# A change to a kernel

A Trainium2 kernel in raw Bass. Each change is traced through the code before it is run; then its result is given, and at the end why.

## The inputs

From the reference program:

~~~python
kernel_name = 'mk_seq_preln_d1_jaxref_r8_d2fe36'
~~~

The reference program's inputs, by name, type and shape:

~~~text
L0_attn_x: float32 [32, 256, 128]
L0_attn_norm_weight: float32 [128]
L0_attn_w_qkv: float32 [3072, 128]
L0_attn_w_out: float32 [128, 1024]
L0_attn_persist_mem: float32 [16, 4, 64]
L0_ffn_wf: float32 [128, 128]
L0_ffn_uf: float32 [128, 128]
L0_ffn_bf: float32 [128]
L0_ffn_wi: float32 [128, 128]
L0_ffn_ui: float32 [128, 128]
L0_ffn_bi: float32 [128]
L0_ffn_wc: float32 [128, 128]
L0_ffn_uc: float32 [128, 128]
L0_ffn_bc: float32 [128]
L0_ffn_wo: float32 [128, 128]
L0_ffn_uo: float32 [128, 128]
L0_ffn_bo: float32 [128]
L0_ffn_in_c: float32 [128]
~~~

## The kernel

This version passes the check below. Parts that the changes do not touch are left out, as marked.

~~~python
import concourse.bass as bass
from concourse import mybir
from contextlib import ExitStack
NB, NT, D = 32, 256, 128
NH, DH, NPM = 16, 64, 4
DI = NH * DH
P = 128
NPAIR = NH // 2
QT = NT // P
NKEY = NT + NPM
NK2 = NKEY - 2 * P
KPAD = 3 * P
# ... lines 13 to 17 left out
WS = 64.0
# ... lines 19 to 21 left out
GATES = 3
# ... lines 23 to 30 left out
def wait(eng, sem, count):
    if isinstance(count, int) and count <= 0:
        return
    eng.wait_ge(sem, count)
def build(nc, x, x_last, w_qkv_t, w_out_t, norm_w, pm_k, pm_v, ffn_w, ffn_b, bo_row, consts, out):
    f32, f16, bf16 = mybir.dt.float32, mybir.dt.float16, mybir.dt.bfloat16
# ... lines 37 to 41 left out
    with ctx:
        def sb(name, shape, dt):
            return ctx.enter_context(nc.sbuf_tensor(name, shape, dt))
        def sem(name):
            return ctx.enter_context(nc.semaphore(name))
        x_sb = sb("x_sb", [P, NB, QT * D], f32)
# ... lines 48 to 51 left out
        pre = sb("pre", [P, NB, QT * D], f32)
# ... lines 53 to 62 left out
        cos = sb("cos", [P, 2 * NT], f32)
        sin = sb("sin", [P, 2 * NT], f32)
        ident_f = sb("ident_f", [P, P], f32)
        ident_b = sb("ident_b", [P, P], bf16)
        ident_h = sb("ident_h", [P, P], f16)
        mask_q = sb("mask_q", [P, SW0], bf16)
        mask_k2 = sb("mask_k2", [P, NT - Q2], bf16)
        sel_pair = sb("sel_pair", [P, NPAIR, P], f16)
        sel_pm = sb("sel_pm", [96, P], f16)
        pm_parts = sb("pm_parts", [96, DI], f16)
        ones_sum = sb("ones_sum", [P, 4, 32], f32)
        bias_raw = sb("bias_raw", [P, 4], f32)
        bias_half = sb("bias_half", [P, 2], f32)
        nw = sb("nw", [P, 1], f32)
        bo_sb = sb("bo_sb", [1, D], f32)
        bo_one = sb("bo_one", [1, P], f32)
        pmk_raw = sb("pmk_raw", [P, NPAIR * NPM], f32)
# ... lines 80 to 84 left out
        sh_u = sb("sh_u", [P, QT + 1], f32)
        sh_r1 = sb("sh_r1", [P, QT + 1], f32)
        sh_r2 = sb("sh_r2", [P, QT + 1], f32)
        sh_r = sb("sh_r", [P, QT + 1], f32)
        expo = sb("expo", [P, QT + 1], f32)
# ... lines 90 to 97 stand in the diff
        k2 = sb("k2", [P, NH, KPAD], f16)
        v_sb = sb("v_sb", [P, 2, DI], f32)
        v2_sb = sb("v2_sb", [P, DI], f32)
        nmax = sb("nmax", [P, QT, 2, 64], f16)
        prob = sb("prob", [P, 4, 2, SCOL], f32)
        raw = sb("raw", [P, NPAIR, NT], f32)
# ... lines 104 to 110 stand in the diff
        sx_c = sb("sx_c", [P, QT], f32)
        sx_mean = sb("sx_mean", [P, QT], f32)
        sx_r = sb("sx_r", [P, QT], f32)
        xn = sb("xn", [P, QT * D], f32)
        xt_hi = sb("xt_hi", [P, NT], f16)
        xt_lo = sb("xt_lo", [P, NT], f16)
        th = sb("th", [P, GATES, NT], f32)
# ... lines 118 to 120 left out
        c_hi = sb("c_hi", [P, NT], f16)
        c_lo = sb("c_lo", [P, NT], f16)
        cf = sb("cf", [P, QT * D], f32)
        v2_dram = nc.dram_tensor("v2_scratch", [P, DI], f32, kind="Internal").ap()
        bank = [ctx.enter_context(nc.psum_tensor(f"bank{i}", [P, 512], f32)) for i in range(8)]
        ps_proj = [bank[0], bank[1]]
        ps_st = [bank[2], bank[3]]
        ps_sm = bank[4]
        ps_pv = bank[5]
        ps_sum = bank[6]
        ps_misc = bank[7]
        S = {n: sem(n) for n in (
            "ld_x0 ld_x1 ld_x2 ld_x3 ld_w ld_c ld_small ld_wo ld_pm ld_end "
# ... lines 134 to 144 stand in the diff
        ld_x = [S[f"ld_x{i}"] for i in range(nchunk)]
        x_d = x.rearrange("b (q p) d -> p b q d", p=P)
        out_d = out.rearrange("b (q p) d -> p b q d", p=P)
        def at3(t, b):
            return t[:, b, :] if isinstance(b, int) else t[:, bass.ds(b, 1), :].rearrange("p o n -> p (o n)")
        def at3s(t, b, lo, hi):
            return t[:, b, lo:hi] if isinstance(b, int) else t[:, bass.ds(b, 1), lo:hi].rearrange("p o n -> p (o n)")
        def iterations(eng, body):
            for j in (0, 1, 2):
                body(j, True, True, j >= 1, j >= 2)
            with eng.Fori(3, NB - 1) as j:
                body(j, True, True, True, True)
            body(NB - 1, False, True, True, True)
            body(NB, False, False, True, True)
            body(NB + 1, False, False, False, True)
        OWN = (slice(0, 64), slice(64, 128))
        block = ctx.enter_context(nc.Block())
        @block.sync
        def _(sp):
            sp.dma_start(x_end[:, :], x_last).then_inc(S["ld_end"], 16)
            for i in range(nchunk):
                sp.dma_start(x_sb[:, i * xb:(i + 1) * xb, :].rearrange("p b (q d) -> p b q d", q=QT),
                             x_d[:, i * xb:(i + 1) * xb, :, :]).then_inc(ld_x[i], 16)
            sp.dma_start(v_sb[0:NPM, 0, :], pm_v).then_inc(S["ld_pm"], 16)
# ... lines 169 to 187 left out
        def _(pool):
            G = nc.gpsimd
            G.memset(expo[:, :], -0.5).then_inc(S["casts_pool"], 1)
            G.memset(v2_sb[:, :], 0.0).then_inc(S["casts_pool"], 1)
            G.memset(nmax[:, :, :, :], 0.0).then_inc(S["casts_pool"], 1)
            G.memset(k2[:, :, :], 0.0).then_inc(S["casts_pool"], 1)
            G.memset(pm_parts[:, :], 0.0).then_inc(S["casts_pool"], 1)
            G.memset(h_hi[:, 0:NPM], 0.0).then_inc(S["casts_pool"], 1)
            G.memset(h_lo[:, 0:NPM], 0.0).then_inc(S["casts_pool"], 1)
            G.memset(bo_one[:, :], WS).then_inc(S["casts_pool"], 1)
            G.memset(eps[:, :], EPS_LN).then_inc(S["casts_pool"], 1)
            G.memset(eps_rms[:, :], EPS_RMS).then_inc(S["casts_pool"], 1)
            def factors(n, count, base):
# ... lines 201 to 203 left out
                def link(ins):
                    k[0] = k[0] + 1
                    ins.then_inc(S["pool_h"], 1)
                    pool.wait_ge(S["pool_h"], k[0])
                link(G.tensor_tensor(u, v, eps[:, 0:n], ALU.add))
                link(G.tensor_tensor(r1, u, expo[:, 0:n], ALU.pow))
                link(G.tensor_tensor(u, r1, r1, ALU.mult))
                link(G.tensor_tensor(u, u, v, ALU.mult))
                link(G.tensor_tensor(u, u, eps_rms[:, 0:n], ALU.add))
                link(G.tensor_tensor(r2, u, expo[:, 0:n], ALU.pow))
                G.tensor_tensor(sh_r[:, 0:n], r1, r2, ALU.mult).then_inc(S["h_rstd"], 1)
# ... lines 215 to 226 stand in the diff
                        c0 = prob[:, s % 4, :, 0:P]
                        c1 = prob[:, s % 4, :, NT:NT + P]
                        G.affine_select(out=c0, in_=c0, compare_op=ALU.is_ge, fill=0.0, base=NPM,
# ... lines 230 to 247 stand in the diff
            A = nc.scalar
            act.dma_start(w_raw, w_qkv_t).then_inc(S["ld_w"], 16)
            act.dma_start(c_raw, consts).then_inc(S["ld_c"], 16)
            act.dma_start(f_raw, ffn_w).then_inc(S["ld_small"], 16)
            act.dma_start(bias_raw[:, :], ffn_b).then_inc(S["ld_small"], 16)
# ... lines 253 to 256 left out
            A.activation(w_hi[:, :], w_raw, ACT.Copy, scale=WS).then_inc(S["casts_act"], 1)
            act.wait_ge(S["ld_small"], 80)
            fr = f_raw.rearrange("p (g n) -> p g n", g=8)
            A.activation(f_hi[:, 0:4, :], fr[:, 0:4, :], ACT.Copy, scale=WS).then_inc(S["casts_act"], 1)
            A.activation(f_hi[:, 4:8, :], fr[:, 4:8, :], ACT.Copy, scale=WS / 2).then_inc(S["casts_act"], 1)
            A.activation(bias_half[:, :], bias_raw[:, 0:2], ACT.Copy, scale=0.5).then_inc(S["casts_act"], 1)
# ... lines 263 to 265 left out
            A.copy(cos[:, :], const("cos")).then_inc(S["casts_act"], 1)
            A.copy(sin[:, :], const("sin")).then_inc(S["casts_act"], 1)
            A.copy(ident_f[:, :], const("ident")).then_inc(S["casts_act"], 1)
            A.copy(ident_b[:, :], const("ident")).then_inc(S["casts_act"], 1)
            A.copy(mask_q[:, :], const("mask_q")).then_inc(S["casts_act"], 1)
            A.copy(mask_k2[:, :], const("mask_k2")).then_inc(S["casts_act"], 1)
            A.copy(sel_pair[:, :, :].rearrange("p c n -> p (c n)"), const("sel_pair")).then_inc(S["casts_act"], 1)
            A.copy(sel_pm[:, :], const("sel_pm")[0:96, :]).then_inc(S["casts_act"], 1)
            A.copy(ident_h[:, :], const("ident")).then_inc(S["casts_act"], 1)
            A.copy(qk1[:, :, NT:NT + KPAD], const("sel_shift").unsqueeze(2).to_broadcast([P, NH, KPAD])).then_inc(S["casts_act"], 1)
            A.copy(ones_sum[:, :, :].rearrange("p c n -> p (c n)"), const("ones_sum")).then_inc(S["casts_act"], 1)
            def h_high(count, read=0):
                act.wait_ge(S["h_tr"], count)
                wait(act, S["v_ready"], read)
                A.activation(h_hi[:, NPM:NKEY], ps_st[0][:, 0:NT], ACT.Copy, scale=nw[:, :]).then_inc(S["h_hi_done"], 1)
            act.wait_ge(S["end_tr"], 1)
            A.activation(h_end[:, 0, :], ps_sum[:, 0:P], ACT.Copy, scale=nw[:, :]).then_inc(S["end_hi"], 1)
            h_high(1)
            for u in range(2):
                act.wait_ge(S["v2_ready"], u + 1)
                A.activation(raw[:, 2 * u:2 * u + 2, :].rearrange("p c n -> p (c n)"), bank[6 + u][:, :], ACT.Copy,
                             scale=1.0 / WS).then_inc(S["v2_copied"], 1)
            def hi(j, s):
                act.wait_ge(S["rope_sum"], NPAIR * j + s + 1)
                wait(act, S["st_ready"], NH * (j - 1) + 2 * s + 2)
                if isinstance(j, int) and j == 0 and s == 0:
                    act.wait_ge(S["casts_pool"], 4)
# ... lines 293 to 307 stand in the diff
                act.wait_ge(S["st_ready"], NH * bj + h + 1)
                if h % 2 == 0:
                    wait(act, S["sum_ready"], 4 * bj + (s - 4) // 2 + 1)
                A.activation(prob[:, s % 4, h % 2, :], ps_st[h % 2][:, 0:SCOL], ACT.Exp).then_inc(S["exp_done"], 1)
            def raw_copy(bj, s):
                act.wait_ge(S["pv_ready"], NPAIR * bj + s + 1)
                if s == 0:
                    wait(act, S["y_ready"], bj)
                if isinstance(bj, int) and bj == 0 and s == 0:
                    act.wait_ge(S["v2_stored"], 16)
                A.activation(raw[:, s, :], ps_pv[:, 0:NT], ACT.Copy, scale=1.0 / RS).then_inc(S["raw_done"], 1)
            def body(j, h, a, b, c):
                bj, cj = j - 1, j - 2
# ... lines 321 to 363 stand in the diff
            iterations(nc.scalar, body)
            act.wait_ge(S["cf_ready"], 1)
            A.copy(cf[:, :], ps_misc[:, 0:NT]).then_inc(S["cf_done"], 1)
            for g in range(8):
                act.wait_ge(S["fin_sum"], g + 1)
                v = pre[:, 4 * g:4 * g + 4, :]
                A.activation(v, v, ACT.Tanh, scale=1.0 / WS).then_inc(S["fin_tanh"], 1)
        @block.vector
        def _(dve):
            V = nc.vector
            chain = [0]
            def link(ins):
                chain[0] += 1
                ins.then_inc(S["dve_pro"], 1)
                dve.wait_ge(S["dve_pro"], chain[0])
            dve.wait_ge(S["casts_act"], 1)
            V.scalar_tensor_tensor(w_lo[:, :], w_raw, WS, w_hi[:, :], ALU.mult, ALU.subtract).then_inc(S["casts_dve"], 1)
            dve.wait_ge(S["casts_act"], 3)
            fr = f_raw.rearrange("p (g n) -> p g n", g=8)
            V.scalar_tensor_tensor(f_lo[:, 0:4, :], fr[:, 0:4, :], WS, f_hi[:, 0:4, :], ALU.mult,
                                   ALU.subtract).then_inc(S["casts_dve"], 1)
            V.scalar_tensor_tensor(f_lo[:, 4:8, :], fr[:, 4:8, :], WS / 2, f_hi[:, 4:8, :], ALU.mult,
                                   ALU.subtract).then_inc(S["casts_dve"], 1)
# ... lines 387 to 408 left out
            def moments(src, diff, tmp, mean, var, lnk):
                lnk(V.tensor_tensor(diff, src[:, :, 1], src[:, :, 4], ALU.subtract))
                lnk(V.tensor_tensor(mean, src[:, :, 1], src[:, :, 4], ALU.add))
                lnk(V.tensor_tensor(tmp, src[:, :, 2], src[:, :, 5], ALU.add))
                lnk(V.scalar_tensor_tensor(diff, diff, 0.25, diff, ALU.mult, ALU.mult))
                lnk(V.tensor_scalar(mean, mean, 0.5, None, ALU.mult))
                return V.scalar_tensor_tensor(var, tmp, 1.0 / D, diff, ALU.mult, ALU.add)
# ... lines 416 to 418 left out
            def h_low(count):
                dve.wait_ge(S["h_hi_done"], count)
                V.scalar_tensor_tensor(h_lo[:, NPM:NKEY], ps_st[0][:, 0:NT], nw[:, :], h_hi[:, NPM:NKEY],
                                       ALU.mult, ALU.subtract).then_inc(S["h_lo_done"], 1)
# ... lines 423 to 427 left out
            moments(sh[:, :, :], sh_diff[:, :], sh_tmp[:, :], sh_mean[:, :], sh_var[:, :], link).then_inc(S["h_stats"], 1)
            dve.wait_ge(S["h_rstd"], 1)
            normalise(QT, x_end[:, :])
            for q in range(QT):
                last = normalise(q, x_sb[:, 0, q * D:(q + 1) * D])
            last.then_inc(S["h_xn"], 1)
            dve.wait_ge(S["end_hi"], 1)
            V.scalar_tensor_tensor(h_end[:, 1, :], ps_sum[:, 0:P], nw[:, :], h_end[:, 0, :],
                                   ALU.mult, ALU.subtract).then_inc(S["end_done"], 1)
            h_low(1)
            for i in range(1, nchunk):
                dve.wait_ge(ld_x[i], 16)
            def body(j, h, a, b, c):
                bj, cj = j - 1, j - 2
                kh, kb, kc = [0], [0], [0]
                def link_h(ins):
                    kh[0] += 1
                    ins.then_inc(S["dve_h"], 1)
                    dve.wait_ge(S["dve_h"], DVE_H * j + kh[0])
                def link_b(ins):
                    kb[0] += 1
                    ins.then_inc(S["dve_b"], 1)
                    dve.wait_ge(S["dve_b"], DVE_B * bj + kb[0])
                def link_c(ins):
# ... lines 452 to 463 stand in the diff
                    dve.wait_ge(S["sm_ready"], NH * j + h + 1)
                    if h == 0:
                        wait(dve, S["nmax_tr"], j)
                        if isinstance(j, int) and j == 0:
                            dve.wait_ge(S["casts_pool"], 3)
# ... lines 469 to 509 stand in the diff
                        link_c(V.scalar_tensor_tensor(c2[:, :], ga[:, :], 0.5, gb[:, :], ALU.mult, ALU.add))
# ... lines 511 to 549 stand in the diff
            iterations(nc.vector, body)
            dve.wait_ge(S["cf_done"], 1)
            def fin_add(g):
                v = pre[:, 4 * g:4 * g + 4, :]
                V.tensor_tensor(v, v, cf[:, :].unsqueeze(1).to_broadcast([P, 4, QT * D]), ALU.add).then_inc(S["fin_sum"], 1)
            def fin_res(g):
                dve.wait_ge(S["fin_tanh"], g + 1)
# ... lines 557 to 563 stand in the diff
                fin_res(g - 1)
            fin_res(7)
        @block.tensor
        def _(pe):
            T = nc.tensor
            pe.wait_ge(S["casts_act"], 15)
            def transpose_x(j):
                pe.wait_ge(S["h_xn"], j + 1)
                for q in range(QT):
                    last = T.transpose(ps_st[0][:, q * P:(q + 1) * P], xn0[:, q * D:(q + 1) * D], ident_f[:, :])
                last.then_inc(S["h_tr"], 1)
            pe.wait_ge(S["h_xn"], 1)
            T.transpose(ps_sum[:, 0:P], xn0[:, QT * D:(QT + 1) * D], ident_f[:, :]).then_inc(S["end_tr"], 1)
# ... lines 577 to 581 left out
            H, W, FW = (h_hi, h_lo), (w_hi, w_lo), (f_hi, f_lo)
            for u in range(2):
                for i, (p, q) in enumerate(SPLIT):
                    last = T.matmul(bank[6 + u][:, :], h_end[:, p, :], W[q][:, 2 * DI + u * 512:2 * DI + u * 512 + 512],
                                    start=(i == 0), stop=(i == 2))
                last.then_inc(S["v2_ready"], 1)
            pe.wait_ge(S["v2_copied"], 2)
            pe.wait_ge(S["ld_wo"], 16)
            def project(j, s):
# ... lines 591 to 596 left out
                for u in range(2):
                    col = u * DI + s * P
                    for i, (p, q) in enumerate(SPLIT):
                        last = T.matmul(ps_proj[s % 2][:, u * NT:(u + 1) * NT], W[q][:, col:col + P],
                                        H[p][:, NPM:NKEY], start=(i == 0), stop=(i == 2))
                last.then_inc(S["qk_proj"], 1)
            def values(j, ns):
                for n in ns:
                    if n < 2:
                        pe.wait_ge(S["qk_read"], NPAIR * j + 7 + n)
                    else:
                        pe.wait_ge(S["v_done"], 4 * j + n - 1)
                    kc, col = n // 2, 2 * DI + (n % 2) * 512
                    for i, (p, q) in enumerate(SPLIT):
                        last = T.matmul(ps_proj[n % 2][:, :], H[p][:, kc * P:kc * P + P], W[q][:, col:col + 512],
                                        start=(i == 0), stop=(i == 2 and kc == 1))
                    if kc == 0:
                        last = T.matmul(ps_proj[n % 2][:, :], sel_pm[:, :], pm_parts[:, (n % 2) * 512:(n % 2) * 512 + 512],
                                        start=False, stop=True)
                    last.then_inc(S["v_ready"], 1)
            def scores_for_max(j, h):
                s, e = h // 2, h % 2
                if e == 0:
                    pe.wait_ge(S["hi_done"], NPAIR * j + s + 1)
                wait(pe, S["max_done"], NH * j + h)
                for q, c0, n in ((0, 0, SW0), (1, SW0, NKEY)):
                    T.matmul(ps_sm[:, c0:c0 + n], qk1[OWN[e], h, q * P:(q + 1) * P], qk1[OWN[e], h, NT:NT + n],
                             start=True, stop=False)
                    last = T.matmul(ps_sm[:, c0 + n - SW0:c0 + n], ident_b[:, :], mask_q[:, :], start=False, stop=True)
# ... lines 626 to 641 stand in the diff
                ps = ps_st[e]
                for kc, q0, c0 in CHUNKS:
                    o = ps[:, c0:c0 + NT - q0]
                    T.matmul(o, qk1[:, h, NT + kc * P:NT + (kc + 1) * P], qk1[:, h, q0:NT], start=True, stop=False)
                    T.matmul(o, k2[:, h, kc * P:(kc + 1) * P], q2[:, h, q0:NT], start=False, stop=(kc < 2))
                last = T.matmul(o, ident_b[:, :], mask_k2[:, :], start=False, stop=True)
                last.then_inc(S["st_ready"], 1)
            def attend(bj, s):
                pe.wait_ge(S["causal_done"], NPAIR * bj + s + 1)
                wait(pe, S["raw_done"], NPAIR * bj + s)
# ... lines 652 to 657 stand in the diff
                        v = v_sb[:, kc, col:col + DH] if kc < 2 else v2_sb[:, col:col + DH]
                        last = T.matmul(ps_pv[64 * e:64 * e + 64, q0:NT], v, prob[:, s % 4, e, c0:c0 + NT - q0],
# ... lines 660 to 667 stand in the diff
                                        prob[:, (2 * g + r // 2) % 4, r % 2, c0:c0 + NT - q0],
                                        start=(g == 0 and kc == 0), stop=(g == 3 and kc == 2))
                last.then_inc(S["sum_ready"], 1)
            def spread(bj, n):
                if n == 0:
                    pe.wait_ge(S["linv_done"], bj + 1)
                    pe.wait_ge(S["raw_done"], NPAIR * bj + NPAIR)
                if n >= 2:
                    pe.wait_ge(S["norm_done"], 4 * bj + n - 1)
                r = (ps_pv, ps_sum)[n % 2]
                for u in range(2):
                    T.matmul(r[:, u * NT:(u + 1) * NT], sel_pair[:, 2 * n + u, :], linv_hi[:, :], start=True, stop=False)
# ... lines 680 to 687 stand in the diff
                                        start=(s == 0 and q == 0), stop=(s == NPAIR - 1 and q == QT - 1),
                                        skip_group_check=True)
                if n == 3:
                    last.then_inc(S["y_ready"], 1)
            def transpose_xn(cj):
                pe.wait_ge(S["xn_ready"], cj + 1)
                for q in range(QT):
                    last = T.transpose(ps_misc[:, q * P:(q + 1) * P], xn[:, q * D:(q + 1) * D], ident_f[:, :])
                last.then_inc(S["xt_ready"], 1)
            def gates(j, cj, a):
                pe.wait_ge(S["xt_lo_done"], cj + 1)
# ... lines 699 to 709 stand in the diff
                        last = T.matmul(o, FW[q][:, 4 + g, :], C[p][:, :], start=False, stop=(i == 2))
                    if g == 1:
# ... lines 712 to 766 stand in the diff
            for t in range(QT):
                o = ps_misc[:, t * D:(t + 1) * D]
                for i, (p, q) in enumerate(SPLIT):
                    T.matmul(o, C[p][:, t * P:(t + 1) * P], FW[q][:, 7, :], start=(i == 0), stop=False)
                last = T.matmul(o, bo_one[:, :], bo_sb[:, :], start=False, stop=True)
            last.then_inc(S["cf_ready"], 1)
def constants():
# ... lines 774 to 781 left out
    ang = np.repeat(ang, 2, axis=1).T
    sign = np.where(np.arange(DH) % 2 == 0, -1.0, 1.0).astype(np.float32)[:, None]
    both = np.array([DH ** -0.5, 1.0], np.float32) / np.float32(WS)
    put("cos", np.concatenate([np.tile(np.cos(ang), (2, 1)) * f for f in both], axis=1))
    put("sin", np.concatenate([np.tile(np.sin(ang) * sign, (2, 1)) * f for f in both], axis=1))
# ... lines 787 to 834 left out
~~~

## The check

Each version is built for the chip and then run in the instruction-level simulator with its race detector on. The run must end, and the outputs must be finite and agree with the reference within bounds. A version can fail by a data race, a semaphore race, a deadlock, NaN or inf, wrong values, a read of memory that it has not written, or a refusal by the build. The simulator fills memory that was never written with NaN and refuses most reads of bytes that still belong to an earlier tile.

## Change 1, to the kernel above

~~~diff
--- before.py
+++ after.py
@@ -90,8 +90,9 @@
         gate_col = sb("gate_col", [P, NPAIR], f32)
         eps = sb("eps", [P, QT + 1], f32)
         eps_rms = sb("eps_rms", [P, QT + 1], f32)
+        x1_col = sb("x1_col", [P, 1], f32)
         xn0 = sb("xn0", [P, (QT + 1) * D], f32)
-        rope_a = sb("rope_a", [P, 2, 2 * NT], f32)
+        rope_a = sb("rope_a", [P, 4, 2 * NT], f32)
         rope_b = sb("rope_b", [P, 2, 2 * NT], f32)
         qk1 = sb("qk1", [P, NH, NT + KPAD], f16)
         q2 = sb("q2", [P, NH, NT], f16)
@@ -104,7 +105,6 @@
         linv = sb("linv", [P, NT], f32)
         linv_hi = sb("linv_hi", [P, NT], f16)
         linv_lo = sb("linv_lo", [P, NT], f16)
-        x1 = sb("x1", [P, QT * D], f32)
         sx = sb("sx", [P, QT, 6], f32)
         sx_a = sb("sx_a", [P, QT], f32)
         sx_b = sb("sx_b", [P, QT], f32)
@@ -134,11 +134,11 @@
             "casts_act casts_dve casts_pool end_tr end_hi end_done v2_ready v2_copied v2_stored "
             "h_stats h_rstd h_xn h_tr h_hi_done h_lo_done "
             "qk_proj qk_read rope_mul rope_sum hi_done hi2_done lo_done sm_ready max_done split_done nmax_tr nmax_copied "
-            "st_ready exp_done causal_done pv_ready raw_done sum_ready linv_done r_ready norm_done y_ready x1_done x1_saved "
+            "st_ready exp_done causal_done pv_ready raw_done sum_ready linv_done r_ready norm_done y_ready x1_done "
             "v_ready v_done v_k2 sx_done sx_rstd xn_ready xt_ready xt_hi_done xt_lo_done gate_ready gate_read state_done "
             "cf_ready cf_done fin_sum fin_tanh fin_out stored "
             "dve_pro dve_h dve_b dve_c pool_h pool_b").split()}
-        DVE_H, DVE_B, DVE_C, POOL_H = 6, 9, 4, 6
+        DVE_H, DVE_B, DVE_C, POOL_H = 6, 3, 10, 6
         SHUF = [i ^ 1 for i in range(32)]
         nchunk = 4
         xb = NB // nchunk
@@ -215,12 +215,14 @@
             pool.wait_ge(S["casts_pool"], 10)
             factors(QT + 1, 1, 0)
             def body(j, h, a, b, c):
-                bj = j - 1
+                bj, cj = j - 1, j - 2
                 for s in range(NPAIR):
-                    slot = s % 2
                     if a:
                         pool.wait_ge(S["qk_read"], NPAIR * j + s + 1)
-                        G.tensor_tensor(rope_b[:, slot, :], rope_b[:, slot, :], sin[:, :], ALU.mult).then_inc(S["rope_mul"], 1)
+                        G.tensor_tensor(rope_b[:, s % 2, :], rope_b[:, s % 2, :], sin[:, :], ALU.mult).then_inc(S["rope_mul"], 1)
+                        pool.wait_ge(S["rope_mul"], NPAIR * j + s + 1)
+                        G.tensor_tensor(rope_a[:, s % 4, :], rope_a[:, s % 4, :], rope_b[:, s % 2, :],
+                                        ALU.add).then_inc(S["rope_sum"], 1)
                     if b:
                         pool.wait_ge(S["exp_done"], NH * bj + 2 * s + 2)
                         G.tensor_tensor(gate_col[:, s:s + 1], expo[:, 0:1], expo[:, 0:1], ALU.mult)
@@ -230,18 +232,13 @@
                                         pattern=[[0, 2], [1, P]], channel_multiplier=-1)
                         G.affine_select(out=c1, in_=c1, compare_op=ALU.is_ge, fill=0.0, base=0,
                                         pattern=[[0, 2], [1, P]], channel_multiplier=-1).then_inc(S["causal_done"], 1)
-                    if a:
-                        pool.wait_ge(S["rope_mul"], NPAIR * j + s + 1)
-                        G.tensor_tensor(rope_a[:, slot, :], rope_a[:, slot, :], rope_b[:, slot, :],
-                                        ALU.add).then_inc(S["rope_sum"], 1)
-                    if h and s == 2:
+                    if h and s == 3:
                         factors(QT, j + 2, POOL_H * (j + 1))
-                if b:
-                    pool.wait_ge(S["sx_done"], bj + 1)
-                    G.tensor_tensor(sx_b[:, :], sx_a[:, :], eps[:, 0:QT], ALU.add).then_inc(S["pool_b"], 1)
-                    pool.wait_ge(S["pool_b"], bj + 1)
-                    G.tensor_tensor(sx_r[:, :], sx_b[:, :], expo[:, 0:QT], ALU.pow).then_inc(S["sx_rstd"], 1)
-                    G.tensor_copy(at3(x_sb, bj), x1[:, :]).then_inc(S["x1_saved"], 1)
+                    if c and s == 2:
+                        pool.wait_ge(S["sx_done"], cj + 1)
+                        G.tensor_tensor(sx_b[:, :], sx_a[:, :], eps[:, 0:QT], ALU.add).then_inc(S["pool_b"], 1)
+                        pool.wait_ge(S["pool_b"], cj + 1)
+                        G.tensor_tensor(sx_r[:, :], sx_b[:, :], expo[:, 0:QT], ALU.pow).then_inc(S["sx_rstd"], 1)
             iterations(nc.gpsimd, body)
         @block.scalar
         def _(act):
@@ -293,15 +290,15 @@
                     act.wait_ge(S["casts_dve"], 5)
                 for e in range(2):
                     h, own, other = 2 * s + e, OWN[e], OWN[1 - e]
-                    qk = rope_a[own, s % 2, :].rearrange("p (u n) -> p u n", u=2)
+                    qk = rope_a[own, s % 4, :].rearrange("p (u n) -> p u n", u=2)
                     o = qk1[own, h, 0:2 * (NT + NPM)].rearrange("p (u n) -> p u n", u=2)[:, :, 0:NT]
                     ins = A.activation(o, qk, ACT.Copy)
                     if e == 1:
                         ins.then_inc(S["hi_done"], 1)
                 for e in range(2):
                     h, own, other = 2 * s + e, OWN[e], OWN[1 - e]
-                    A.activation(k2[own, h, NPM:NKEY], rope_a[own, s % 2, NT:2 * NT], ACT.Copy)
-                    ins = A.activation(q2[other, h, :], rope_a[own, s % 2, 0:NT], ACT.Copy)
+                    A.activation(k2[own, h, NPM:NKEY], rope_a[own, s % 4, NT:2 * NT], ACT.Copy)
+                    ins = A.activation(q2[other, h, :], rope_a[own, s % 4, 0:NT], ACT.Copy)
                 ins.then_inc(S["hi2_done"], 1)
             def exp(bj, h):
                 s = h // 2
@@ -321,43 +318,45 @@
                 for s in range(NPAIR):
                     if b:
                         exp(bj, 2 * s)
+                        exp(bj, 2 * s + 1)
                     if a and s >= 1:
                         hi(j, s - 1)
-                    if b:
-                        exp(bj, 2 * s + 1)
-                    if b and s >= 1:
-                        raw_copy(bj, s - 1)
-                    if c and s == 1:
+                    if c and s == 3:
                         act.wait_ge(S["xt_ready"], cj + 1)
                         wait(act, S["gate_ready"], 2 * cj)
                         A.activation(xt_hi[:, :], ps_misc[:, 0:NT], ACT.Copy).then_inc(S["xt_hi_done"], 1)
-                    if c and s == 3:
+                    if b and s >= 1:
+                        raw_copy(bj, s - 1)
+                    if c and s == 5:
                         act.wait_ge(S["gate_ready"], 2 * cj + 1)
                         wait(act, S["state_done"], cj)
-                        A.activation(th[:, 0, :], ps_proj[0][:, 0:NT], ACT.Tanh, bias=bias_half[:, 0:1],
+                        A.activation(th[:, 0, :], ps_misc[:, 0:NT], ACT.Tanh, bias=bias_half[:, 0:1],
                                      scale=0.5 / WS)
-                        A.activation(th[:, 1, :], ps_proj[0][:, NT:2 * NT], ACT.Tanh, bias=bias_half[:, 1:2],
+                        A.activation(th[:, 1, :], ps_misc[:, NT:2 * NT], ACT.Tanh, bias=bias_half[:, 1:2],
                                      scale=0.5 / WS).then_inc(S["gate_read"], 1)
                         act.wait_ge(S["gate_ready"], 2 * cj + 2)
-                        A.activation(th[:, 2, :], ps_proj[1][:, 0:NT], ACT.Tanh, bias=bias_raw[:, 2:3],
+                        A.activation(th[:, 2, :], ps_proj[0][:, 0:NT], ACT.Tanh, bias=bias_raw[:, 2:3],
                                      scale=1.0 / WS)
-                        A.activation(at3(pre, cj), ps_proj[1][:, NT:2 * NT], ACT.Copy).then_inc(S["gate_read"], 1)
+                        A.activation(at3(pre, cj), ps_proj[0][:, NT:2 * NT], ACT.Copy).then_inc(S["gate_read"], 1)
                 if a:
+                    def value_copy(n):
+                        act.wait_ge(S["v_ready"], 4 * j + n + 1)
+                        if n == 0:
+                            wait(act, S["pv_ready"], NPAIR * j)
+                        A.activation(v_sb[:, n // 2, (n % 2) * 512:(n % 2) * 512 + 512], ps_proj[n % 2][:, :], ACT.Copy,
+                                     scale=1.0 / WS).then_inc(S["v_done"], 1)
                     hi(j, NPAIR - 1)
+                    for n in range(4):
+                        value_copy(n)
+                if h:
+                    h_high(j + 2, 4 * j + 4)
                 if b:
                     raw_copy(bj, NPAIR - 1)
                 if a:
-                    for n in range(4):
-                        act.wait_ge(S["v_ready"], 4 * j + n + 1)
-                        A.activation(v_sb[:, n // 2, (n % 2) * 512:(n % 2) * 512 + 512], ps_proj[n % 2][:, :], ACT.Copy,
-                                     scale=1.0 / WS).then_inc(S["v_done"], 1)
-                if h:
-                    h_high(j + 2, 4 * j + 4)
-                if a:
                     act.wait_ge(S["nmax_tr"], j + 1)
-                    for s0, s1 in ((0, 2), (2, NPAIR)):
+                    for s0, s1 in ((0, 1), (1, NPAIR)):
                         for e in range(2):
-                            m = ps_sum[:, :].bitcast(f16)[OWN[1 - e], 0:NT]
+                            m = ps_misc[:, :].bitcast(f16)[OWN[1 - e], 0:NT]
                             ins = A.activation(qk1[OWN[1 - e], 2 * s0 + e:2 * s1:2, 0:NT],
                                                m.unsqueeze(1).to_broadcast([64, s1 - s0, NT]), ACT.Copy)
                         ins.then_inc(S["nmax_copied"], 1)
@@ -452,12 +451,12 @@
                     kc[0] += 1
                     ins.then_inc(S["dve_c"], 1)
                     dve.wait_ge(S["dve_c"], DVE_C * cj + kc[0])
-                def low(s):
-                    dve.wait_ge(S["hi2_done"], NPAIR * j + s + 1)
+                def low(t, s):
+                    dve.wait_ge(S["hi2_done"], NPAIR * t + s + 1)
                     for e in range(2):
                         h, own, other = 2 * s + e, OWN[e], OWN[1 - e]
-                        V.tensor_tensor(q2[own, h, :], rope_a[own, s % 2, 0:NT], qk1[own, h, 0:NT], ALU.subtract)
-                        ins = V.tensor_tensor(k2[other, h, NPM:NKEY], rope_a[own, s % 2, NT:2 * NT],
+                        V.tensor_tensor(q2[own, h, :], rope_a[own, s % 4, 0:NT], qk1[own, h, 0:NT], ALU.subtract)
+                        ins = V.tensor_tensor(k2[other, h, NPM:NKEY], rope_a[own, s % 4, NT:2 * NT],
                                               k2[own, h, NPM:NKEY], ALU.subtract)
                     ins.then_inc(S["lo_done"], 1)
                 def maxima(h):
@@ -469,41 +468,64 @@
                     V.tensor_reduce(nmax[:, 0, 0, h:h + 1], ps_sm[:, 0:SW0], AX.X, ALU.max, negate=True)
                     V.tensor_reduce(nmax[:, 1, 0, h:h + 1], ps_sm[:, SW0:SW0 + NKEY], AX.X, ALU.max,
                                     negate=True).then_inc(S["max_done"], 1)
+                def divide(n):
+                    dve.wait_ge(S["r_ready"], 4 * cj + n + 1)
+                    if n == 0:
+                        dve.wait_ge(S["raw_done"], NPAIR * cj + NPAIR)
+                    r = (ps_pv, ps_sum)[n % 2]
+                    o = raw[:, 2 * n:2 * n + 2, :].rearrange("p c n -> p (c n)")
+                    V.tensor_tensor(o, r[:, :], o, ALU.mult).then_inc(S["norm_done"], 1)
                 for s in range(NPAIR):
                     if a:
                         dve.wait_ge(S["qk_proj"], NPAIR * j + s + 1)
-                        wait(dve, S["lo_done"], NPAIR * j + s - 1)
-                        V.tensor_tensor(rope_a[:, s % 2, :], ps_proj[s % 2][:, :], cos[:, :], ALU.mult)
+                        wait(dve, S["lo_done"], NPAIR * j + s - 3)
+                        wait(dve, S["rope_sum"], NPAIR * j + s - 1)
+                        V.tensor_tensor(rope_a[:, s % 4, :], ps_proj[s % 2][:, :], cos[:, :], ALU.mult)
                         V.stream_shuffle(rope_b[:, s % 2, :], ps_proj[s % 2][:, :], SHUF).then_inc(S["qk_read"], 1)
                         if s >= 2:
                             maxima(2 * s - 4)
-                        if s >= 1:
-                            low(s - 1)
-                        if s >= 2:
-                            maxima(2 * s - 3)
-                    if h and s == 1:
+                    if c and s <= 1:
+                        divide(2 * s)
+                    if s < 2:
+                        if b:
+                            low(bj, NPAIR - 2 + s)
+                    elif a:
+                        low(j, s - 2)
+                    if c and s <= 1:
+                        divide(2 * s + 1)
+                    if a and s >= 2:
+                        maxima(2 * s - 3)
+                    if c and s == 1:
+                        dve.wait_ge(S["y_ready"], cj + 1)
+                        V.tensor_tensor(at3(x_sb, cj), ps_misc[:, 0:QT * D], at3(x_sb, cj), ALU.add).then_inc(S["x1_done"], 1)
+                        dve.wait_ge(S["x1_done"], cj + 1)
+                        V.tensor_tensor(x1_col[:, 0:1], expo[:, 0:1], expo[:, 0:1], ALU.mult)
+                        V.bn_stats(sx[:, 0, :], at3s(x_sb, cj, 0, D))
+                        link_c(V.bn_stats(sx[:, 1, :], at3s(x_sb, cj, D, 2 * D)))
+                        moments(sx[:, :, :], sx_b[:, :], sx_c[:, :], sx_mean[:, :], sx_a[:, :], link_c).then_inc(S["sx_done"], 1)
+                    if h and s == 2:
                         dve.wait_ge(S["h_xn"], j + 1)
                         V.bn_stats(sh[:, 0, :], at3s(x_sb, j + 1, 0, D))
                         link_h(V.bn_stats(sh[:, 1, :], at3s(x_sb, j + 1, D, 2 * D)))
                         moments(sh[:, 0:QT, :], sh_diff[:, 0:QT], sh_tmp[:, 0:QT], sh_mean[:, 0:QT], sh_var[:, 0:QT],
                                 link_h).then_inc(S["h_stats"], 1)
-                    if h and s == 4:
+                    if h and s == 5:
                         dve.wait_ge(S["h_rstd"], j + 2)
                         dve.wait_ge(S["h_tr"], j + 1)
                         for q in range(QT):
                             last = normalise(q, at3s(x_sb, j + 1, q * D, (q + 1) * D))
                         last.then_inc(S["h_xn"], 1)
-                    if c and s == 0:
+                    if c and s == 2:
                         dve.wait_ge(S["sx_rstd"], cj + 1)
                         wait(dve, S["xt_ready"], cj)
                         for q in range(QT):
-                            last = V.tensor_scalar(xn[:, q * D:(q + 1) * D], x1[:, q * D:(q + 1) * D],
+                            last = V.tensor_scalar(xn[:, q * D:(q + 1) * D], at3s(x_sb, cj, q * D, (q + 1) * D),
                                                    sx_mean[:, q:q + 1], sx_r[:, q:q + 1], ALU.subtract, ALU.mult)
                         last.then_inc(S["xn_ready"], 1)
-                    if c and s == 1:
+                    if c and s == 4:
                         dve.wait_ge(S["xt_hi_done"], cj + 1)
                         V.tensor_tensor(xt_lo[:, :], ps_misc[:, 0:NT], xt_hi[:, :], ALU.subtract).then_inc(S["xt_lo_done"], 1)
-                    if c and s == 4:
+                    if c and s == 6:
                         dve.wait_ge(S["gate_read"], 2 * cj + 2)
                         link_c(V.scalar_tensor_tensor(ga[:, :], th[:, 0, :], 1.0, c2[:, :], ALU.add, ALU.mult))
                         link_c(V.scalar_tensor_tensor(gb[:, :], th[:, 1, :], 1.0, th[:, 2, :], ALU.add, ALU.mult))
@@ -511,39 +533,21 @@
                         link_c(V.tensor_copy(c_hi[:, :], c2[:, :]))
                         V.tensor_tensor(c_lo[:, :], c2[:, :], c_hi[:, :], ALU.subtract).then_inc(S["state_done"], 1)
                 if a:
-                    low(NPAIR - 1)
                     maxima(12)
                     maxima(13)
+                    maxima(14)
+                if h:
+                    h_low(j + 2)
+                if a:
+                    maxima(15)
+                    dve.wait_ge(S["max_done"], NH * j + NH)
+                    V.tensor_copy(nmax[:, :, 1, 0:NH], nmax[:, :, 0, 0:NH]).then_inc(S["split_done"], 1)
                 if b:
                     dve.wait_ge(S["sum_ready"], 4 * bj + 4)
                     link_b(V.reciprocal(linv[:, :], ps_sum[:, 0:NT]))
-                if a:
-                    maxima(14)
-                if b:
                     link_b(V.tensor_scalar(linv[:, :], linv[:, :], RS, None, ALU.mult))
                     link_b(V.tensor_copy(linv_hi[:, :], linv[:, :]))
                     V.tensor_tensor(linv_lo[:, :], linv[:, :], linv_hi[:, :], ALU.subtract).then_inc(S["linv_done"], 1)
-                if a:
-                    maxima(15)
-                if h:
-                    h_low(j + 2)
-                if a:
-                    dve.wait_ge(S["max_done"], NH * j + NH)
-                    V.tensor_copy(nmax[:, :, 1, 0:NH], nmax[:, :, 0, 0:NH]).then_inc(S["split_done"], 1)
-                if b:
-                    dve.wait_ge(S["raw_done"], NPAIR * bj + NPAIR)
-                    for n in range(4):
-                        dve.wait_ge(S["r_ready"], 4 * bj + n + 1)
-                        r = (ps_pv, ps_sum)[n % 2]
-                        o = raw[:, 2 * n:2 * n + 2, :].rearrange("p c n -> p (c n)")
-                        V.tensor_tensor(o, r[:, :], o, ALU.mult).then_inc(S["norm_done"], 1)
-                    dve.wait_ge(S["y_ready"], bj + 1)
-                    wait(dve, S["x1_saved"], bj)
-                    V.tensor_tensor(x1[:, :], ps_misc[:, 0:QT * D], at3(x_sb, bj), ALU.add).then_inc(S["x1_done"], 1)
-                    dve.wait_ge(S["x1_done"], bj + 1)
-                    V.bn_stats(sx[:, 0, :], x1[:, 0:D])
-                    link_b(V.bn_stats(sx[:, 1, :], x1[:, D:2 * D]))
-                    moments(sx[:, :, :], sx_b[:, :], sx_c[:, :], sx_mean[:, :], sx_a[:, :], link_b).then_inc(S["sx_done"], 1)
                 assert not h or kh[0] == DVE_H
                 assert not b or kb[0] == DVE_B
                 assert not c or kc[0] == DVE_C
@@ -557,7 +561,6 @@
                 v = pre[:, 4 * g:4 * g + 4, :]
                 o = x_sb[:, 4 * g:4 * g + 4, :]
                 V.tensor_tensor(o, o, v, ALU.add).then_inc(S["fin_out"], 1)
-            dve.wait_ge(S["x1_saved"], NB)
             fin_add(0)
             for g in range(1, 8):
                 fin_add(g)
@@ -626,16 +629,16 @@
                 last.then_inc(S["sm_ready"], 1)
             def transpose_max(j):
                 pe.wait_ge(S["split_done"], j + 1)
-                wait(pe, S["norm_done"], 4 * j)
-                o = ps_sum[:, :].bitcast(f16)
+                wait(pe, S["gate_read"], 2 * (j - 2) + 1)
+                o = ps_misc[:, :].bitcast(f16)
                 for q in range(QT):
                     last = T.transpose(o[:, q * P:(q + 1) * P], nmax[:, q, :, :].rearrange("p a b -> p (a b)"),
                                        ident_h[:, :])
                 last.then_inc(S["nmax_tr"], 1)
             def scores_t(bj, h):
                 s, e = h // 2, h % 2
-                if h in (0, 4):
-                    pe.wait_ge(S["nmax_copied"], 2 * bj + 1 + h // 4)
+                if h in (0, 2):
+                    pe.wait_ge(S["nmax_copied"], 2 * bj + 1 + h // 2)
                 if e == 0:
                     pe.wait_ge(S["lo_done"], NPAIR * bj + s + 1)
                 wait(pe, S["exp_done"], NH * bj + h - 1)
@@ -652,6 +655,7 @@
                 if s == 0:
                     pe.wait_ge(S["v_done"], 4 * bj + 4)
                     pe.wait_ge(S["v_k2"], 16 * bj + 16)
+                    wait(pe, S["norm_done"], 4 * bj)
                 for kc, q0, c0 in CHUNKS:
                     for e in range(2):
                         col = (2 * s + e) * DH
@@ -660,8 +664,6 @@
                                         start=(kc == 0), stop=(kc == 2))
                 last.then_inc(S["pv_ready"], 1)
             def sums(bj, g):
-                if g == 0:
-                    pe.wait_ge(S["nmax_copied"], 2 * bj + 2)
                 for kc, q0, c0 in CHUNKS:
                     for r in range(4):
                         last = T.matmul(ps_sum[32 * r:32 * r + 32, q0:NT], ones_sum[:, g, :],
@@ -680,8 +682,10 @@
                     last = T.matmul(r[:, u * NT:(u + 1) * NT], sel_pair[:, 2 * n + u, :], linv_lo[:, :],
                                     start=False, stop=True)
                 last.then_inc(S["r_ready"], 1)
-            def project_out(bj, n):
+            def project_out(bj, n, b):
                 pe.wait_ge(S["norm_done"], 4 * bj + n + 1)
+                if n == 0 and b:
+                    pe.wait_ge(S["nmax_copied"], 2 * (bj + 2))
                 for s in (2 * n, 2 * n + 1):
                     for q in range(QT):
                         last = T.matmul(ps_misc[:, q * D:(q + 1) * D], raw[:, s, q * P:(q + 1) * P], wo_sb[:, s, :],
@@ -699,11 +703,9 @@
                 wait(pe, S["state_done"], cj)
                 X, C = (xt_hi, xt_lo), (c_hi, c_lo)
                 if a:
-                    pe.wait_ge(S["qk_read"], NPAIR * j + 3)
+                    pe.wait_ge(S["qk_read"], NPAIR * j + 5)
                 for g in range(GATES):
-                    if g == 2 and a:
-                        pe.wait_ge(S["qk_read"], NPAIR * j + 4)
-                    o = ps_proj[g // 2][:, (g % 2) * NT:(g % 2) * NT + NT]
+                    o = (ps_misc, ps_proj[0])[g // 2][:, (g % 2) * NT:(g % 2) * NT + NT]
                     for i, (p, q) in enumerate(SPLIT):
                         T.matmul(o, FW[q][:, g, :], X[p][:, :], start=(i == 0), stop=False)
                     for i, (p, q) in enumerate(SPLIT):
@@ -712,55 +714,62 @@
                         last.then_inc(S["gate_ready"], 1)
                 for t in range(QT):
                     for i, (p, q) in enumerate(SPLIT):
-                        last = T.matmul(ps_proj[1][:, NT + t * D:NT + (t + 1) * D], X[p][:, t * P:(t + 1) * P],
+                        last = T.matmul(ps_proj[0][:, NT + t * D:NT + (t + 1) * D], X[p][:, t * P:(t + 1) * P],
                                         FW[q][:, 3, :], start=(i == 0), stop=(i == 2))
                 last.then_inc(S["gate_ready"], 1)
             def body(j, h, a, b, c):
                 bj, cj = j - 1, j - 2
                 for s in range(NPAIR):
                     if a:
-                        if c and s in (4, 5):
-                            pe.wait_ge(S["gate_read"], 2 * cj + s - 3)
+                        if c and s == 6:
+                            pe.wait_ge(S["gate_read"], 2 * cj + 2)
                         project(j, s)
                         if s >= 2:
                             scores_for_max(j, 2 * s - 4)
+                    if c and s == 1:
+                        project_out(cj, 1, b)
+                        spread(cj, 3)
                     if b:
                         scores_t(bj, 2 * s)
                         scores_t(bj, 2 * s + 1)
-                        if s >= 1:
-                            attend(bj, s - 1)
+                    if c and s == 0:
+                        spread(cj, 0)
+                        spread(cj, 1)
+                        project_out(cj, 0, b)
+                        spread(cj, 2)
+                    if c and s == 1:
+                        project_out(cj, 2, b)
+                        project_out(cj, 3, b)
+                    if b and s >= 1:
+                        attend(bj, s - 1)
                         if s in (2, 4, 6):
                             sums(bj, s // 2 - 1)
                     if a and s >= 2:
                         scores_for_max(j, 2 * s - 3)
-                    if c and s == 1:
+                    if c and s == 3:
                         transpose_xn(cj)
-                    if c and s == 3:
+                    if c and s == 5:
                         gates(j, cj, a)
-                if b:
-                    attend(bj, NPAIR - 1)
-                    sums(bj, 3)
                 if a:
                     scores_for_max(j, 12)
                     values(j, (0,))
+                    scores_for_max(j, 13)
+                    values(j, (1,))
+                if b:
+                    attend(bj, NPAIR - 1)
+                if a:
+                    values(j, (2,))
+                if b:
+                    sums(bj, 3)
+                if a:
+                    scores_for_max(j, 14)
+                    values(j, (3,))
                 if h:
                     wait(pe, S["exp_done"], NH * bj + NH - 1)
                     transpose_x(j + 1)
                 if a:
-                    scores_for_max(j, 13)
-                    values(j, (1, 2))
-                    scores_for_max(j, 14)
-                    values(j, (3,))
                     scores_for_max(j, 15)
-                if b:
-                    for n in range(4):
-                        spread(bj, n)
-                        if n >= 1:
-                            project_out(bj, n - 1)
-                if a:
                     transpose_max(j)
-                if b:
-                    project_out(bj, 3)
             iterations(nc.tensor, body)
             pe.wait_ge(S["state_done"], NB)
             C = (c_hi, c_lo)
~~~

### Trace

1. Hunks in order.
- Buffers: `x1_col` added, `rope_a` goes from 2 to 4 slots, `x1` is removed.
- Semaphores: `x1_saved` removed; `DVE_B` 9→3, `DVE_C` 4→10.
- Pool: the rope add follows its multiply; `factors` moves to s==3; the sx rstd work moves to `c and s == 2`; the x1 copy goes.
- ACT: slot `s % 4`; both exps precede `hi`; xt copy at s==3; gates at s==5 from `ps_misc` and `ps_proj[0]`; value copies wait on `pv_ready`; nmax is read from `ps_misc`, split (0,1),(1,8).
- DVE: `low` lags two steps and crosses iterations; divide, x1 and sx move to the c stage; the tail is reordered.
- PE: `transpose_max` writes `ps_misc`; waits change in `scores_t`, `attend`, `sums`, `project_out` and `gates`; spread and project_out move to s=0,1 of the c stage.

2. `rope_a` slots. The write at s waits `lo_done >= 8j+s-3`, which is `low` of step s-4, the last user of slot s%4. For j=3, s=0 the count is 21, which is low(2,4). For s=2 it is 23, low(2,6), issued at s=0 by `low(bj, NPAIR - 2 + s)`. For s=3 it is 24, low(2,7), issued at s=1. Each is issued on DVE before its wait. `low` waits `hi2_done`, so ACT's reads are covered too. At j=32 the b branch still issues low(31,6) and low(31,7), so the last scores get their data.

3. `rope_b` keeps two slots. Is shuffle s safe against Pool's add of s-2? `wait(dve, S["rope_sum"], NPAIR * j + s - 1)` counts exactly that add. Pool's add also waits on its own multiply through `rope_mul`, so the Q7 cores' lack of mutual order does not matter.

4. Late `low(bj,6)` reads `qk1[own]` and `k2[own]` for heads 12 and 13. The overwriter hi(j,6) waits `st_ready` 16bj+14; scores_t(bj,12) before it waits `lo_done` 8bj+7. Ordered. The nmax copy writes the other 64 partitions of each head, so it does not meet that read.

5. `ps_misc` now has five uses; one iteration j, middle trip.
- project_out(cj,0) waits `nmax_copied >= 2*(cj+2) = 2j`: both copies of iterations 0..j-1. That closes ACT's read of the transposed maxima.
- DVE adds y after `y_ready`; transpose_xn waits `xn_ready`, issued after that add.
- gates wait `xt_lo_done`, which follows `xt_hi_done`; both readers are finished.
- transpose_max(j) waits `gate_read >= 2(j-2)+1`, placed on the second Tanh. ACT has finished both halves.
For j=1 the count is negative and skipped; the earlier reader is iteration 0's nmax copy, and scores_t(0,2) waits `nmax_copied` 2 first. At j=33 b is False, so no nmax wait exists; the last use is the gates of j=32, and `norm_done` comes from DVE after it waited `gate_read` 2cj+2. Ordered there too.

6. Can a `start` flag spoil the y sum? project_out starts only at s==0, q==0, and clears the whole bank's bits by the Trainium skill's PSUM page. Until n=3 the PE writes only ps_pv, ps_sum, ps_proj and ps_st. Nothing intervenes. Gate groups 0 and 1 share the bank but finish one after another, so clearing bits leaves the finished data.

7. `ps_proj[0]` for gate 2. project(j,4) fills it; `qk_read >= 8j+5` is its shuffle. project(j,6) waits `gate_read` 2cj+2. project(j,5) uses bank 1. With a False at j=32, attend(31,0) has waited `v_done` 128; at j=33, `state_done >= 31` implies the previous gate read. While ACT reads `ps_misc`, PE writes bank 0, a different bank.

8. `ps_pv` and `ps_sum`. spread(cj,0) waits `linv_done` and all `raw_done` of cj, so the reciprocal and raw copies are over. spread 2 and 3 wait `norm_done` 4cj+1 and 4cj+2, the divides of the same banks. attend(bj,0) waits `norm_done` 4bj = 4cj+4, and sums(bj,0) comes at s=2 after it. The dropped `nmax_copied` wait in sums belonged to maxima in ps_sum, which are gone.

9. `raw`: raw_copy(bj,0) waits `y_ready` bj, which is cj+1, so project_out's reads are done. `linv*` is rewritten in the tail after DVE waited `r_ready` 4cj+4.

10. Is there a cycle at s=0,1? PE s=0 issues spread 0,1; DVE after rope 0 does divide 0, then low(bj,6) (its hi2 came in j-1), then divide 1. PE s=1: project(1), project_out 1, spread 3, scores 2,3, project_out 2,3; DVE divides 2 and 3, then waits `y_ready`. scores 2,3 need exps 0 and 1, which ACT issues at s=0. attend(0) follows; ACT's raw_copy(0) needs it and y, both in hand. It moves.

11. s=2 to 6. DVE s=2 waits `sx_rstd`; Pool reaches it after exps 4 and 5, fed by PE s=2. transpose_xn at PE s=3 needs that xn. ACT waits `xt_ready` after exps 6, 7 and hi(2), all fed before. DVE s=4 takes `xt_hi_done`, gates at s=5 take `xt_lo_done`, ACT's wait at s=5 stands after raw_copy(4). `factors` at s==3 precedes the `h_rstd` wait at s==5. No back edge.

12. Tail. value_copy(0) waits `pv_ready` 8j, which is attend(bj,7). That attend needs raw_done 8bj+7, and raw_copy(6) sits at ACT s=7. values(2) needs value_copy(0) and stands after the attend. sfm 14 needs maxima 13; transpose_x precedes sfm 15; DVE does h_low between maxima 14 and 15. h_high waits v_ready 4j+4, given before transpose_x. The split copy then releases transpose_max. No cycle.

13. v_sb is overwritten only after all attends of bj, by the same wait; copies n>0 follow on ACT's FIFO. ps_st[0]: h_low's read precedes split_done, transpose_max and so the next scores.

14. x_sb in place: the add at cj waits itself through `x1_done` before bn_stats. Its input comes from PSUM only once, which VectorE allows. fin_res reads x_sb on DVE, so the removed `x1_saved` wait has no foreign writer left to cover. `x1_col` reads `expo`, the first Pool memset; DVE waited `casts_pool` 3 at j=0.

15. Counts: link_b is called 3 times; link_c is 1 + 5 in moments + 4 = 10. Both asserts hold. pool_b counts cj+1. sx_a and sx_b are rewritten only after `sx_rstd`. The tensors' own bytes grow 4096-1024+4 = 3076 a partition; the total cannot be formed because lines 48-51, 53-62, 80-84 and 118-120 are left out.

16. Project's waits (lines 591 to 596) and the sync block are left out. The printed order does have value copies before h_high and h_low. No fault was found. The riskiest access is project_out's write to the shared `ps_misc`; `pe.wait_ge(S["nmax_copied"], 2 * (bj + 2))` closes it. The forecast is a pass.

Verdict before the run: it passes the check (chance of passing: 88 in 100).

### Result

The version passed the check.

## Why change 1 passed

A near version failed with a data race:

~~~text
PsumBankConflict: PSUM bank conflict (core 0): PE WRITE(bank7) and the earlier Activation READ(bank7) both use PSUM bank 7, partitions 0-31, and nothing orders them: the earlier instruction is Activation instruction #2743 and engine PE is only synchronized with Activation instructions through #2741.
Prior Instruction I-1386 : ACT Activation out=[dt.float16@qk1_set+1920:[[10240, 64], [1280, 7], [1, 256]]] in=[dt.float16@bank7_set:[[1024, 64], [0, 7], [1, 256]], 0, 1, 0] func=ActivationFunctionType.Copy  update:S[nmax_copied]++1
[cut]
~~~

From that version to this one:

~~~diff
--- before.py
+++ after.py
@@ -91,4 +91,5 @@
         eps = sb("eps", [P, QT + 1], f32)
         eps_rms = sb("eps_rms", [P, QT + 1], f32)
+        x1_col = sb("x1_col", [P, 1], f32)
         xn0 = sb("xn0", [P, (QT + 1) * D], f32)
         rope_a = sb("rope_a", [P, 4, 2 * NT], f32)
@@ -499,4 +500,5 @@
                         V.tensor_tensor(at3(x_sb, cj), ps_misc[:, 0:QT * D], at3(x_sb, cj), ALU.add).then_inc(S["x1_done"], 1)
                         dve.wait_ge(S["x1_done"], cj + 1)
+                        V.tensor_tensor(x1_col[:, 0:1], expo[:, 0:1], expo[:, 0:1], ALU.mult)
                         V.bn_stats(sx[:, 0, :], at3s(x_sb, cj, 0, D))
                         link_c(V.bn_stats(sx[:, 1, :], at3s(x_sb, cj, D, 2 * D)))
@@ -681,7 +683,7 @@
                                     start=False, stop=True)
                 last.then_inc(S["r_ready"], 1)
-            def project_out(bj, n, a):
+            def project_out(bj, n, b):
                 pe.wait_ge(S["norm_done"], 4 * bj + n + 1)
-                if n == 0 and a:
+                if n == 0 and b:
                     pe.wait_ge(S["nmax_copied"], 2 * (bj + 2))
                 for s in (2 * n, 2 * n + 1):
@@ -726,5 +728,5 @@
                             scores_for_max(j, 2 * s - 4)
                     if c and s == 1:
-                        project_out(cj, 1, a)
+                        project_out(cj, 1, b)
                         spread(cj, 3)
                     if b:
@@ -734,9 +736,9 @@
                         spread(cj, 0)
                         spread(cj, 1)
-                        project_out(cj, 0, a)
+                        project_out(cj, 0, b)
                         spread(cj, 2)
                     if c and s == 1:
-                        project_out(cj, 2, a)
-                        project_out(cj, 3, a)
+                        project_out(cj, 2, b)
+                        project_out(cj, 3, b)
                     if b and s >= 1:
                         attend(bj, s - 1)
~~~

The easiest place to break is `ps_misc`, bank 7, which now holds both the transposed maxima and y. ACT reads the maxima at the end of iteration j-1, and `project_out(cj, 0, b)` overwrites the bank in iteration j. The line that orders the two is `pe.wait_ge(S["nmax_copied"], 2 * (bj + 2))`, which comes to 2j, under `if n == 0 and b:`.

The guard matters in one trip, `body(NB, False, False, True, True)`: a is False while b and c are True. There cj is 30 and the wait is for 64, both copies of j=31. With the near version's `a` guard the wait vanished there. PE had then waited only in `scores_t(31, 0)`, for 63, the first pair of copies; 64 was asked for only by `scores_t(31, 2)`, after the write.

The message fits. The ACT read covers 7 heads from offset 1920, which is head 3, so it is the last copy of the `(1, NPAIR)` pass. It is instruction #2743, and PE was synchronized through #2741, which is likely the first pass's increment. The PE write is likely `project_out(30, 0)`; the message does not name it.

In `body(NB + 1, ...)` b is False, but PE has already seen 64. The rule against two engines in one bank and quadrant comes from the message and the PSUM page; the ordering comes from the code.

The trace in hindsight. The forecast was right. Step 5 decided it, and step 16 named the same line. Recounted: `lo_done` 21, 23 and 24 for j=3; `nmax_copied` 2j; 3 calls of `link_b`; 1 + 5 + 4 = 10 calls of `link_c`; 4096 - 1024 + 4 = 3076 bytes.

Step 5 worked a middle trip, j=1 and j=33, but not j=32, the only trip in which the choice of `b` over `a` counts. Its formula 2j covers that trip, giving 64. The pass settles the SBUF space left open in step 15 and, for the simulator, the left-out `project` waits and sync block named in step 16. It settles nothing about the chip.

To carry over. When a change moves two uses from different pipeline stages onto one PSUM bank, check the guard of the ordering wait in each drain trip where the stage flags differ, not only in a middle trip.
